# A change to a kernel

A Trainium2 kernel in raw Bass. Each change is traced through the code before it is run; then its result is given, and at the end why.

## The inputs

The reference program's inputs, by name, type and shape:

~~~text
L0_attn_x: float32 [4, 512, 128]
L0_attn_Wq: float32 [128, 128]
L0_attn_bq: float32 [128]
L0_attn_Wk: float32 [128, 128]
L0_attn_bk: float32 [128]
L0_attn_Wv: float32 [128, 256]
L0_attn_bv: float32 [256]
L0_attn_Wg: float32 [128, 256]
L0_attn_bg: float32 [256]
L0_attn_Wo: float32 [256, 128]
L0_attn_bo: float32 [128]
L0_ffn_wqkv: float32 [2, 128, 1536]
L0_ffn_q_scale: float32 [2, 64]
L0_ffn_k_scale: float32 [2, 64]
L0_ffn_wo: float32 [2, 512, 128]
L0_ffn_ln_g: float32 [2, 128]
L0_ffn_ln_b: float32 [2, 128]
L0_ffn_w1: float32 [2, 128, 682]
L0_ffn_b1: float32 [2, 682]
L0_ffn_w2: float32 [2, 341, 128]
L0_ffn_b2: float32 [2, 128]
L1_attn_Wk: float32 [128, 128]
L1_attn_Wq: float32 [128, 128]
L1_attn_Wv: float32 [128, 128]
L1_attn_Wo: float32 [128, 128]
L1_attn_bo: float32 [128]
L1_attn_kln_g: float32 [8]
L1_attn_kln_b: float32 [8]
L1_attn_qln_g: float32 [8]
L1_attn_qln_b: float32 [8]
L1_ffn_w1_w: float32 [512, 128]
L1_ffn_w1_s: float32 [512]
L1_ffn_w2_w: float32 [512, 128]
L1_ffn_w2_s: float32 [512]
L1_ffn_h1_w: float32 [512, 512]
L1_ffn_h1_s: float32 [512]
L1_ffn_h2_w: float32 [512, 512]
L1_ffn_h2_s: float32 [512]
L1_ffn_w3_w: float32 [128, 512]
L1_ffn_w3_s: float32 [128]
~~~

## The kernel

This version passes the check below. Parts that the changes do not touch are left out, as marked.

~~~python
from contextlib import ExitStack
import concourse.bass as bass
from concourse import mybir
ALU = mybir.AluOpType
ACT = mybir.ActivationFunctionType
F32 = mybir.dt.float32
F32R = mybir.dt.float32r
I32 = mybir.dt.int32
BF16 = mybir.dt.bfloat16
AX = mybir.AxisListType.X
P = 128
S = 512
NT = 4
G = 8
D = 128
H1, K1, V1 = 16, 8, 16
H2, D2, WIN = 8, 64, 64
HID = 341
KB = [128, 128, 85]
H3, D3 = 16, 8
EPS = 1e-5
def offsets(parts):
    at, out = 0, {}
    for name, width in parts:
        out[name] = (at, width)
        at += width
    return out, at
WEIGHTS, WEIGHTS_WIDTH = offsets(
# ... lines 29 to 33 left out
WEIGHT_CUTS = [0, WEIGHTS["wo1"][0], WEIGHTS["qkv2_0"][0], WEIGHTS["qkv2_1"][0], WEIGHTS["f1"][0], WEIGHTS_WIDTH]
ROWS, ROWS_WIDTH = offsets(
    [("bvg1", 512), ("bo1", D), ("b2_0", D), ("b2_1", D), ("bo3", D), ("s3", D),
     ("g3", 256), ("b3", 256), ("qs0", 256), ("qs1", 256)])
CONSTS, CONSTS_WIDTH = offsets(
# ... lines 39 to 42 left out
MASKS_WIDTH = 2 * P
CONST_CUTS = [0, CONSTS["rot1"][0], CONSTS["band_first"][0], CONSTS_WIDTH]
ROW_CUTS = [0, ROWS["b2_0"][0], ROWS_WIDTH]
def build(nc, x, wts, rows, consts, out):
    with ExitStack() as ctx:
        def sb(name, shape, dt=F32):
            return ctx.enter_context(nc.sbuf_tensor(name, shape, dt))
        def sem(name):
            return ctx.enter_context(nc.semaphore(name))
        W = sb("weights", [P, WEIGHTS_WIDTH])
        R = sb("rowconsts", [P, ROWS_WIDTH])
        C = sb("consts_sb", [P, CONSTS_WIDTH])
# ... lines 55 to 65 left out
        qS = sb("q_strips", [P, 2, S], F32R)
        qS2 = sb("q_strips_shifted", [P, 2, S], F32R)
        kS = sb("k_strips", [P, 3, S], F32R)
# ... lines 69 to 71 left out
        ARENA = 21200
        STAGING = 19600
        arena = sb("arena", [P, ARENA])
        def carve(sizes):
            offs, end = offsets(sizes)
            assert end <= ARENA, end
            return {k: arena[:, a:a + w] for k, (a, w) in offs.items()}
        def w_(name):
            a, n = WEIGHTS[name]
            return W[:, a:a + n]
        def r_(name):
            a, n = ROWS[name]
            return R[:, a:a + n]
        def c_(name):
            a, n = CONSTS[name]
            return C[:, a:a + n]
        ident = c_("ident")
        VW = H1 * (V1 + 1)
# ... lines 90 to 111 left out
        VA = H2 * (D2 + 1)
# ... lines 113 to 136 left out
        QS = a3["QS"].rearrange("p (g h r) -> p g h r", g=G, h=H3)
        KS = a3["KS"].rearrange("p (g h r) -> p g h r", g=G, h=H3)
# ... lines 139 to 149 left out
        h04 = a4["h0"].rearrange("p (b k s) -> p b k s", b=2, k=4)
        h14 = a4["h1"].rearrange("p (b k s) -> p b k s", b=2, k=4)
# ... lines 152 to 154 left out
        banks = ctx.enter_context(nc.psum_tensor("bank", [P, 8 * 512], F32))
        psum = [banks[:, 512 * i:512 * i + 512] for i in range(8)]
        def pair_view(i):
            return banks[:, 1024 * i:1024 * i + 1024].rearrange("p (h j) -> p h j", h=2)
# ... lines 159 to 169 left out
        def counter(name):
            s = sem(name)
            cleared.append(s)
            return s
# ... lines 174 to 208 left out
        (pe_f1, pe_f2, silu_ready, h0_ready, pe_h1, h1_ready, pe_h2, h2_ready, pe_w3, z4_scaled, out_ready) = (
            counter(n) for n in ("pe_f1", "pe_f2", "silu_ready", "h0_ready", "pe_h1", "h1_ready", "pe_h2",
                                 "h2_ready", "pe_w3", "z4_scaled", "out_ready"))
        place = {}
        last = [None] * 8
        turn = [0]
        def take(pe, key, until, bank=None):
            if bank is None:
                bank = turn[0] % 7
                turn[0] += 1
            for s, v in last[bank] or []:
                pe.wait_ge(s, v)
            last[bank] = until
            place[key] = bank
            return psum[bank]
        def held(key):
            return psum[place[key]]
        def hn_seen(n):
            l, g = divmod(n, G)
            return (2 + G) * l + 2 + g + 1
        def retention_end(eng):
            eng.drain().then_inc(retention_done, 1)
            eng.wait_ge(retention_done, 4)
        def pair_end(eng, it):
            eng.drain().then_inc(arrived, 1)
            eng.wait_ge(go, it + 1)
            eng.sem_inc(settle)
        A_GROUPS = [[(3, 0)], [(0, 0), (2, P)], [(1, 0)]]
        B_GROUPS = [[(0, 0)], [(1, 0), (3, 3 * P)], [(2, 0)]]
        NF = 6
        LAST = NF * G
        def fill_of(f):
            return f // NF, f % NF // 2, f % 2
        def b_fill_at(f):
            i = f - NF - 2
            return i if 0 <= i < LAST else None
        Q2_AT = {NF * (u + 1) + 1: u for u in range(G)}
        Q_AT = {NF * u + 3: u + 1 for u in range(G - 1)}
        K_AT = {NF * u + 4: u + 1 for u in range(G - 1)}
        V_AT = {NF * (u + 1) + 2 + 2 * i + 1 + 2: (u, i) for u in range(G) for i in range(3)}
        OUT_AT = {NF * (u + 1) + 10: u for u in range(G)}
        HEADS_AT = {NF * (u + 1) + 11: u for u in range(G)}
        WEIGHTED_AT = {NF * (u + 1) + 12: u for u in range(G)}
        PROJECT_AT = {1: 4, 2: 5, 5: 6, 6: 7}
        STATS_AT = {2: 4, 3: 5, 6: 6, 7: 7}
        SCALE_AT = {9: 4, 10: 5, 11: 6, 12: 7}
        HIGH_AT = {10: 4, 11: 5, 12: 6, 13: 7}
        LOW_AT = {12: 4, 13: 5, 14: 6, 15: 7}
        GATHER_AT = NF * 6 + 2
        FINISH_AT = {NF * 7: 0, NF * 7 + 2: 1, NF * 7 + 3: 2, NF * 7 + 4: 3}
        FINISHED_AT = {f + 1: g for f, g in FINISH_AT.items()}
        END = max(WEIGHTED_AT) + 1
        vS_count, total = {}, [0] * 4
        for n in range(2 * G):
            total[n % 4] += 16
            vS_count[n] = total[n % 4]
            if n % NT < NT - 1:
                total[(n + 1) % 4] += 16
        FIRST_TILES = (0,)
        LN1, LN2, LN3, LN4 = 0, 8, 32, 40
        def tile(t):
            return slice(1 + t * P, 1 + (t + 1) * P)
        block = ctx.enter_context(nc.Block())
        @block.tensor
        def _(pe):
            def transposes(bank, sources, n=None):
                for i, src in enumerate(sources):
                    mm = pe.transpose(bank[:, i * P:(i + 1) * P], src, ident)
                return mm
            def features(c, b, ready, count):
                bank = take(pe, ("xT", c), [(xT_ready, c + 1)])
                pe.wait_ge(ready, count)
                transposes(bank, [xM[:, 4 * b + t, :] for t in range(NT)]).then_inc(pe_xT, 1)
            def retention():
                for b in range(2):
                    features(b, b, x_first[b], 16)
                for b in range(2):
                    pe.wait_ge(loaded[0], 16)
                    pe.wait_ge(xT_ready, b + 1)
                    for kind in range(4):
                        i = 4 * b + kind
                        bank = take(pe, ("qk1", i), [(qk1_scaled, i + 1)])
                        pe.matmul(bank[:], w_("qk1")[:, kind * P:(kind + 1) * P], hT[:, b, 1:S + 1],
                                  start=True, stop=True).then_inc(pe_qk1, 1)
                    for t in range(NT):
                        g = 4 * b + t
# ... lines 295 to 300 left out
                def scores(g):
                    b, t = divmod(g, NT)
                    for c in range(4):
                        pe.wait_ge(qx_ready, 4 * g + c + 1)
                        bank = take(pe, ("sc", g, c), [(PT1_ready, 4 * g + c + 1)])
                        pe.matmul(bank[:], kT1[:, b, t * P:(t + 1) * P], qx1[g % 2][:, 4 * c:4 * c + 4, :],
                                  start=True, stop=True).then_inc(pe_sc, 1)
# ... lines 308 to 328 left out
                def project(g):
                    pe.wait_ge(loaded[1], 16)
                    pe.wait_ge(y_ready, g + 1)
                    bank = take(pe, ("yT", g), [(yT_ready, g + 1)])
                    transposes(bank, [y1[:, g % 2, 0:P], y1[:, g % 2, P:2 * P]]).then_inc(pe_yT, 1)
                    bank = take(pe, ("wo1", g), [(z1_ready, g + 1)])
                    pe.wait_ge(yT_ready, g + 1)
                    for k in range(2):
                        mm = pe.matmul(bank[:, 0:P], yT1[:, g % 2, k * P:(k + 1) * P],
                                       w_("wo1")[:, k * P:(k + 1) * P], start=(k == 0), stop=(k == 1))
                    mm.then_inc(pe_wo1, 1)
# ... lines 340 to 460 left out
            def widen(l, b, kb):
                i, K = 3 * (2 * l + b) + kb, KB[kb]
                pe.wait_ge(hT_ready, 4 * l + 2 + b + 1)
                for name, at, done, until in (("wg", HID, pe_wg, gel_ready), ("wa", 0, pe_wa, hh_ready)):
                    bank = take(pe, (name, i), [(until, i + 1)])
                    pe.matmul(bank[0:K, :], w_(f"w1_{l}")[:, at + kb * P:at + kb * P + K],
                              hT[:, b, 1:S + 1], start=True, stop=True).then_inc(done, 1)
            def normed(l, g):
                n = G * l + g
                b, t = divmod(g, NT)
                i = 4 * l + 2 + b
                if t == 0:
                    take(pe, ("hT", i), [(hT_ready, i + 1)], bank=7)
                pe.wait_ge(hn_ready, n + 1)
                mm = pe.transpose(held(("hT", i))[:, t * P:(t + 1) * P], hn2[:, g % 2, :], ident)
                mm.then_inc(pe_hT, 1)
            def causal():
                filled = [0]
                def project(g, bank):
                    b, t = divmod(g, NT)
                    bank = take(pe, ("qkv3", g), [(v3_ready, g + 1)], bank=bank)
                    pe.matmul(bank[:, 0:384], hT[:, b, tile(t)], w_("qkv3"), start=True, stop=True)\
                        .then_inc(pe_qkv3, 1)
                def features3(b):
                    bank = take(pe, ("xT", 2 + b), [(xT_ready, 2 + b + 1)], bank=6)
                    pe.wait_ge(xM_ready, G + NT * (b + 1))
                    transposes(bank, [xM[:, 4 * b + t, :] for t in range(NT)]).then_inc(pe_xT, 1)
                def strip_sources(src, u):
                    b, quad = divmod(u, 4)
                    return [src[:, 4 * b + t, 4 * quad:4 * quad + 4, :].rearrange("p h r -> p (h r)")
                            for t in range(NT)]
                def q_strips(u):
                    pe.wait_ge(strips_ready, NT * (u // 4 + 1))
                    bank = take(pe, ("qS", u), [(qS_ready, u + 1)], bank=6)
                    transposes(bank, strip_sources(QS, u)).then_inc(pe_qS, 1)
                def k_strips(u):
                    bank = take(pe, ("kS", u), [(kS_ready, u + 1)], bank=6)
                    transposes(bank, strip_sources(KS, u)).then_inc(pe_kS, 1)
                def shifted_strips(u):
                    pe.wait_ge(negmax_ready, u + 1)
                    bank = take(pe, ("qS2", u), [(qS2_ready, u + 1)], bank=6)
                    transposes(bank, strip_sources(QS, u)).then_inc(pe_qS2, 1)
                def next_pair(key, until):
                    i = filled[0] % 3
                    filled[0] += 1
                    for n in range(2):
                        take(pe, (key, n), until, bank=2 * i + n)
                    place[key] = i
                    return i
                def masked(bank, col, table):
                    return pe.matmul(bank[:, col:col + P], ident_bf[:], masks_bf[:, table, :],
                                     start=False, stop=True, skip_group_check=True)
                def fill_a(f):
                    u, group, p = fill_of(f)
                    if f % NF == 0:
                        pe.wait_ge(qS_ready, u + 1)
                        pe.wait_ge(kS_ready, u + 1)
                    i = next_pair(("A", f), [(mx_ready, f + 1)])
                    for n in range(2):
                        h = 2 * p + n
                        rows = slice(32 * h, 32 * h + 32)
                        for t, at in A_GROUPS[group]:
                            pe.matmul(psum[2 * i + n][:, at:at + (t + 1) * P], qS[rows, u % 2, t * P:(t + 1) * P],
                                      kS[rows, u % 3, 0:(t + 1) * P], start=(at == 0), stop=False,
                                      skip_group_check=True)
                    for n in range(2):
                        for t, at in A_GROUPS[group]:
                            mm = masked(psum[2 * i + n], at + t * P, 0)
                    mm.then_inc(pe_A, 1)
                def fill_b(f):
                    u, group, p = fill_of(f)
                    if f % NF == 0:
                        pe.wait_ge(qS2_ready, u + 1)
                    i = next_pair(("B", f), [(E_ready, f + 1)])
                    for n in range(2):
                        h = 2 * p + n
                        rows = slice(32 * h, 32 * h + 32)
                        for t, at in B_GROUPS[group]:
                            pe.matmul(psum[2 * i + n][:, at:at + (NT - t) * P], kS[rows, u % 3, t * P:(t + 1) * P],
                                      qS2[rows, u % 2, t * P:S], start=(at == 0), stop=False, skip_group_check=True)
                    for n in range(2):
                        for t, at in B_GROUPS[group]:
                            mm = masked(psum[2 * i + n], at, 1)
                    mm.then_inc(pe_B, 1)
                def values(u, group):
                    b, quad = divmod(u, 4)
                    if group == 0:
                        take(pe, ("o3", u), [(oS_ready, u + 1)], bank=7)
                        pe.wait_ge(v3_ready, NT * (b + 1))
                    pe.wait_ge(E_ready, NF * u + 2 * group + 2)
                    for t, at in B_GROUPS[group]:
                        for h in range(4):
                            mm = pe.matmul(psum[7][32 * h:32 * h + 32, t * P:S], vp[:, 4 * b + t, 4 * quad + h, :],
                                           PT3[group][:, h, at:at + (NT - t) * P],
                                           start=(t == 0), stop=(t == 2), skip_group_check=True)
                    mm.then_inc(pe_V, 1)
                def head_outputs(u):
                    bank = take(pe, ("oS", u), [(oN_ready, u + 1)], bank=6)
                    pe.wait_ge(oS_ready, u + 1)
                    transposes(bank, [oS3[:, t * P:(t + 1) * P] for t in range(NT)]).then_inc(pe_oS, 1)
                def gather(b):
                    pe.wait_ge(oN_ready, 4 * (b + 1))
                    bank = take(pe, ("oN", b), [(oNT_ready, b + 1)], bank=6)
                    transposes(bank, [oN3[:, 4 * b + t, :, :].rearrange("p h d -> p (h d)") for t in range(NT)])\
                        .then_inc(pe_oN, 1)
                def finish(g, bank):
                    b, t = divmod(g, NT)
                    pe.wait_ge(oNT_ready, b + 1)
                    bank = take(pe, ("wo3", g), [(z3_ready, g + 1)], bank=bank)
                    pe.matmul(bank[:, 0:P], hT[:, b, tile(t)], w_("wo3"), start=True, stop=True).then_inc(pe_wo3, 1)
                pe.wait_ge(centred3, 1)
                features3(0)
                pe.wait_ge(xT_ready, 3)
                for g in range(NT):
                    project(g, g)
                q_strips(0)
                k_strips(0)
                for f in range(END):
                    if f < LAST:
                        fill_a(f)
                    if f == 0:
                        features3(1)
                    if f in PROJECT_AT:
                        pe.wait_ge(xT_ready, 4)
                        project(PROJECT_AT[f], 6)
                    if f in Q2_AT:
                        shifted_strips(Q2_AT[f])
                    if b_fill_at(f) is not None:
                        fill_b(b_fill_at(f))
                    if f in V_AT:
                        values(*V_AT[f])
                    if f in HEADS_AT:
                        head_outputs(HEADS_AT[f])
                    if f in Q_AT:
                        q_strips(Q_AT[f])
                    if f in K_AT:
                        k_strips(K_AT[f])
                    if f == GATHER_AT:
                        gather(0)
                    if f in FINISH_AT:
                        finish(FINISH_AT[f], 6)
                gather(1)
                for g in range(NT, G):
                    finish(g, g - NT)
            def mlp():
                for b in range(2):
                    features(4 + b, b, xM_ready, 2 * G + NT * (b + 1))
                for b in range(2):
                    pe.wait_ge(xT_ready, 4 + b + 1)
                    for k in range(4):
                        i = 4 * b + k
                        for name, done, until in (("f1", pe_f1, silu_ready), ("f2", pe_f2, h0_ready)):
                            bank = take(pe, (name, i), [(until, i + 1)])
                            pe.matmul(bank[:], w_(name)[:, k * P:(k + 1) * P], hT[:, b, 1:S + 1],
                                      start=True, stop=True).then_inc(done, 1)
                def hidden(name, src, have, done, until, b):
                    pe.wait_ge(have, 4 * (b + 1))
                    for k in range(4):
                        i = 4 * b + k
                        bank = take(pe, (name, i), [(until, i + 1)])
                        for c in range(4):
                            mm = pe.matmul(bank[:], w_(name)[:, 512 * c + k * P:512 * c + (k + 1) * P],
                                           src[:, b, c, :], start=(c == 0), stop=(c == 3))
                        mm.then_inc(done, 1)
                def narrow(b):
                    pe.wait_ge(h2_ready, 4 * (b + 1))
                    for t in range(NT):
                        g = NT * b + t
                        bank = take(pe, ("w3", g), [(z4_scaled, g + 1)])
                        for c in range(4):
                            mm = pe.matmul(bank[:, 0:P], h04[:, b, c, t * P:(t + 1) * P],
                                           w_("w3")[:, c * P:(c + 1) * P], start=(c == 0), stop=(c == 3))
                        mm.then_inc(pe_w3, 1)
                for b in range(2):
                    hidden("h1", h04, h0_ready, pe_h1, h1_ready, b)
                for b in range(2):
                    hidden("h2", h14, h1_ready, pe_h2, h2_ready, b)
                    if b == 1:
                        narrow(0)
                narrow(1)
            pe.wait_ge(consts_loaded[0], 16)
            with pe.Fori(0, 2) as it:
                retention()
                retention_end(pe)
                pe.wait_ge(consts_loaded[2], 16)
# ... lines 646 to 659 left out
        def _(dve):
            steps = [0]
            def link(ins):
                steps[0] += 1
                ins.then_inc(dve_step, 1)
                dve.wait_ge(dve_step, steps[0])
            def norm_stats(k, parts):
                for i, part in enumerate(parts):
                    link(dve.bn_stats(stats[:, 6 * i:6 * i + 6], part))
                link(dve.bn_aggr(meanvar[:, k % 4, :], stats[:, 0:6 * len(parts)]))
                dve.tensor_scalar(vareps[:, k % 4:k % 4 + 1], meanvar[:, k % 4, 1:2], EPS, None, ALU.add)\
                    .then_inc(var_ready, 1)
            def norm_apply(k, dst, src):
                dve.wait_ge(rstd_ready, k + 1)
                return dve.tensor_scalar(dst, src, meanvar[:, k % 4, 0:1], rstd[:, k % 4:k % 4 + 1],
                                         ALU.subtract, ALU.mult)
# ... lines 676 to 698 left out
                def masked(g):
                    if g >= 2:
                        dve.wait_ge(pe_o1, g - 1)
                    for c in range(4):
                        dve.wait_ge(pe_sc, 4 * g + c + 1)
                        dve.tensor_tensor(PT1[:, g % 2, 4 * c:4 * c + 4, :],
                                          held(("sc", g, c))[:].rearrange("p (h j) -> p h j", h=4),
                                          c_("causal1").unsqueeze(1).to_broadcast([P, 4, P]), ALU.mult)\
                            .then_inc(PT1_ready, 1)
# ... lines 708 to 743 left out
                def gated(g):
                    dve.wait_ge(grstd_ready, g + 1)
                    dve.wait_ge(cg_ready, g + 1)
                    if g >= 2:
                        dve.wait_ge(pe_yT, g - 1)
                    dve.tensor_tensor(y1[:, g % 2, :].rearrange("p (h d) -> p h d", h=H1), cg1[:, g % 2],
                                      grstd1[:, g % 2, :].unsqueeze(2).to_broadcast([P, H1, V1]), ALU.mult)\
                        .then_inc(y_ready, 1)
                def residual(g):
                    dve.wait_ge(pe_wo1, g + 1)
                    dve.wait_ge(xb1_ready, 1)
                    if g >= 2:
                        dve.wait_ge(xM_ready, g - 1)
                    dve.tensor_tensor(z1[:, g % 2, :], held(("wo1", g))[:, 0:P], xi[:, g, :], ALU.add)\
                        .then_inc(z1_ready, 1)
                    dve.wait_ge(z1_ready, g + 1)
                    norm_stats(LN1 + g, [z1[:, g % 2, :]])
# ... lines 761 to 791 left out
            def gated_hidden(l, b, kb):
                i, K = 3 * (2 * l + b) + kb, KB[kb]
                dve.wait_ge(gel_ready, i + 1)
                dve.wait_ge(pe_wa, i + 1)
                dve.scalar_tensor_tensor(out=hh2[0:K, b, kb, :], in0=held(("wa", i))[0:K, :],
                                         scalar=w_(f"b1_{l}")[0:K, kb:kb + 1], in1=gel2[0:K, i % 2, :],
                                         op0=ALU.add, op1=ALU.mult).then_inc(hh_ready, 1)
# ... lines 799 to 805 left out
                def shifted_stats(g):
                    n = G * l + g
                    dve.wait_ge(pe_hs, n + 1)
                    if n >= 2:
                        dve.wait_ge(pe_hT, hn_seen(n - 2))
                    dve.tensor_copy(hn2[:, g % 2, 64:P], held(("hs", n))[:, 0:64]).then_inc(hs_kept, 1)
                    dve.wait_ge(hs_kept, n + 1)
                    dve.wait_ge(xa_ready, n + 1)
                    norm_stats(first + g, [xi[:, g, 0:64], hn2[:, g % 2, 64:P]])
                def shifted_normed(g):
                    norm_apply(first + g, hn2[:, g % 2, 0:64], xi[:, g, 0:64])
                    norm_apply(first + g, hn2[:, g % 2, 64:P], hn2[:, g % 2, 64:P]).then_inc(hn_ready, 1)
# ... lines 818 to 909 left out
            def centre_weights():
                qk = w_("qkv3")[:, 0:256].rearrange("p (h d) -> p h d", h=32)
                mean = a2["rn"].unsqueeze(2)
                link(dve.tensor_reduce(a2["rn"], qk, AX, ALU.add))
                link(dve.tensor_scalar(mean, mean, 1.0 / D3, None, ALU.mult))
                dve.tensor_tensor(qk, qk, mean.to_broadcast([P, 32, D3]), ALU.subtract).then_inc(centred3, 1)
            def causal():
                def stats3(g):
                    dve.wait_ge(sq3_ready, g + 1)
                    ss = a3["ss"]
                    dve.tensor_reduce(ss, sq3[:, g % 2], AX, ALU.add).then_inc(ss3_read, 1)
                    dve.wait_ge(ss3_read, g + 1)
                    link(dve.tensor_scalar(var3[:, g % NT, :], ss, 1.0 / D3, EPS, ALU.mult, ALU.add))
                def roots():
                    v, y = a3["z"][:, 0:128], a3["rs"]
                    half, t = a3["z"][:, 128:256], a3["t"]
                    link(dve.tensor_single_scalar(y.bitcast(I32), v.bitcast(I32), 1, ALU.arith_shift_right))
                    link(dve.tensor_scalar(y.bitcast(I32), y.bitcast(I32), -1.0, float(0x5F3759DF),
                                           ALU.mult, ALU.add))
                    link(dve.tensor_scalar(half, v, -0.5, None, ALU.mult))
                    for _ in range(4):
                        link(dve.tensor_tensor(t, y, y, ALU.mult))
                        link(dve.tensor_tensor(t, t, half, ALU.mult))
                        link(dve.scalar_tensor_tensor(out=y, in0=t, scalar=1.5, in1=y, op0=ALU.add, op1=ALU.mult))
                def scale(g):
                    dve.wait_ge(cen3_ready, g + 1)
                    n, flat = cen3[:, g % NT], cen3[:, g % NT].rearrange("p h d -> p (h d)")
                    ins = dve.tensor_tensor(n, n, rs3[:, g % NT, :].unsqueeze(2).to_broadcast([P, 32, D3]), ALU.mult)
                    if g < NT:
                        link(ins)
                        link(dve.tensor_tensor(flat, flat, gb3[:, 0:256], ALU.mult))
                        dve.tensor_tensor(flat, flat, gb3[:, 256:512], ALU.add).then_inc(affine3, 1)
                    else:
                        ins.then_inc(scaled3, 1)
                def low(g):
                    dve.wait_ge(hi_placed, g + 1)
                    n = cen3[:, g % NT]
                    if g == 0:
                        dve.wait_ge(strips_blank, 2)
                    dve.tensor_tensor(QS[:, g, :, 16:24], n[:, 0:16, :], QS[:, g, :, 0:8], ALU.subtract)
                    dve.tensor_tensor(KS[:, g, :, 8:16], n[:, 16:32, :], KS[:, g, :, 0:8], ALU.subtract)\
                        .then_inc(strips_ready, 1)
                def maxima(f):
                    u, group, p = fill_of(f)
                    dve.wait_ge(pe_A, f + 1)
                    scores = pair_view(place["A", f])
                    for t, at in A_GROUPS[group]:
                        ins = dve.tensor_reduce(mx3[:, u % 2, t, 2 * p:2 * p + 2], scores[:, :, at:at + (t + 1) * P],
                                                AX, ALU.max)
                    ins.then_inc(mx_ready, 1)
                def negated(u):
                    b, quad = divmod(u, 4)
                    dve.wait_ge(mx_ready, NF * (u + 1))
                    mx = mx3[:, u % 2]
                    if u:
                        dve.wait_ge(negmax_ready, u)
                    neg = neg3[:].bitcast(F32).rearrange("p (t h) -> p t h", t=NT)
                    link(dve.tensor_scalar(neg3[:].rearrange("p (t h) -> p t h", t=NT), mx, -1.0, None, ALU.mult))
                    dst = QS[:, 4 * b:4 * b + 4, 4 * quad:4 * quad + 4, :]
                    dve.tensor_copy(dst[:, :, :, 24], neg)
                    dve.scalar_tensor_tensor(out=dst[:, :, :, 25], in0=mx, scalar=-1.0, in1=neg,
                                             op0=ALU.mult, op1=ALU.subtract).then_inc(negmax_ready, 1)
                def weighted(u):
                    b, quad = divmod(u, 4)
                    dve.wait_ge(pe_oS, u + 1)
                    o = held(("oS", u))[:].rearrange("p (t h r) -> p t h r", t=NT, h=4)
                    link(dve.reciprocal(r3[:], o[:, :, :, D3]))
                    dve.tensor_tensor(oN3[:, 4 * b:4 * b + 4, 4 * quad:4 * quad + 4, :], o[:, :, :, 0:D3],
                                      r3[:].unsqueeze(3).to_broadcast([P, NT, 4, D3]), ALU.mult)\
                        .then_inc(oN_ready, 1)
                def finish(g):
                    dve.wait_ge(pe_wo3, g + 1)
                    dve.wait_ge(xb3_ready, 1)
                    if g >= 2:
                        dve.wait_ge(xM_ready, 2 * G + g - 1)
                    dve.tensor_tensor(z3[:, g % 2, :], held(("wo3", g))[:, 0:P], xi[:, g, :], ALU.add)\
                        .then_inc(z3_ready, 1)
                    dve.wait_ge(z3_ready, g + 1)
                    norm_stats(LN3 + g, [z3[:, g % 2, :]])
                    if g >= 1:
                        norm_apply(LN3 + g - 1, xM[:, g - 1, :], z3[:, (g - 1) % 2, :]).then_inc(xM_ready, 1)
                for g in range(NT):
                    stats3(g)
                roots()
                for g in range(NT):
                    scale(g)
                for g in range(NT):
                    low(g)
                for f in range(END):
                    if f < LAST:
                        maxima(f)
                        if f % NF == NF - 1:
                            negated(f // NF)
                    if f in STATS_AT:
                        stats3(STATS_AT[f])
                        if STATS_AT[f] == G - 1:
                            roots()
                    if f in SCALE_AT:
                        scale(SCALE_AT[f])
                    if f in LOW_AT:
                        low(LOW_AT[f])
                    if f in WEIGHTED_AT:
                        weighted(WEIGHTED_AT[f])
                    if f in FINISHED_AT:
                        finish(FINISHED_AT[f])
                for g in range(NT, G):
                    finish(g)
                norm_apply(LN3 + G - 1, xM[:, G - 1, :], z3[:, (G - 1) % 2, :]).then_inc(xM_ready, 1)
            def mlp():
                for i in range(2 * 4):
                    b, k = divmod(i, 4)
                    dve.wait_ge(silu_ready, i + 1)
                    dve.wait_ge(pe_f2, i + 1)
                    dve.scalar_tensor_tensor(out=h04[:, b, k, :], in0=held(("f2", i))[:],
                                             scalar=w_("s4")[:, 4 + k:5 + k], in1=silu4[:, i % 2, :],
                                             op0=ALU.mult, op1=ALU.mult).then_inc(h0_ready, 1)
                for g in range(G):
                    dve.wait_ge(pe_w3, g + 1)
                    dve.tensor_tensor(t4[:, g % 2, :], held(("w3", g))[:, 0:P], r_("s3"), ALU.mult)\
                        .then_inc(z4_scaled, 1)
                    dve.wait_ge(z4_scaled, g + 1)
                    if g >= 2:
                        dve.wait_ge(out_ready, g - 1)
                    link(dve.tensor_tensor(z4[:, g % 2, :], t4[:, g % 2, :], xM[:, g, :], ALU.add))
                    norm_stats(LN4 + g, [z4[:, g % 2, :]])
                    if g >= 1:
                        norm_apply(LN4 + g - 1, xi[:, g - 1, :], z4[:, (g - 1) % 2, :]).then_inc(out_ready, 1)
                norm_apply(LN4 + G - 1, xi[:, G - 1, :], z4[:, (G - 1) % 2, :]).then_inc(out_ready, 1)
# ... lines 1038 to 1052 left out
        def _(act):
            def evac(dst, src):
                return act.activation(dst, src, ACT.Copy)
            def features(c, b):
                act.wait_ge(pe_xT, c + 1)
                evac(hT[:, b, 1:S + 1], held(("xT", c))[:]).then_inc(xT_ready, 1)
# ... lines 1059 to 1155 left out
            def normed_features(l, b):
                i = 4 * l + 2 + b
                act.wait_ge(pe_hT, (2 + G) * l + 2 + NT * (b + 1))
                act.activation(hT[:, b, 1:S + 1], held(("hT", i))[:], ACT.Identity,
                               bias=w_(f"ln2_{l}")[:, 1:2], scale=w_(f"ln2_{l}")[:, 0:1]).then_inc(hT_ready, 1)
# ... lines 1161 to 1171 left out
            def causal():
                def projected(g):
                    act.wait_ge(pe_qkv3, g + 1)
                    bank = held(("qkv3", g))
                    if g >= NT:
                        act.wait_ge(strips_ready, g - NT + 1)
                    evac(cen3[:, g % NT].rearrange("p h d -> p (h d)"), bank[:, 0:256]).then_inc(cen3_ready, 1)
                    if g >= 2:
                        act.wait_ge(ss3_read, g - 1)
                    act.activation(sq3[:, g % 2].rearrange("p h d -> p (h d)"), bank[:, 0:256], ACT.Square)\
                        .then_inc(sq3_ready, 1)
                    evac(vp[:, g, :, 0:D3], bank[:, 256:384].rearrange("p (h d) -> p h d", h=H3))\
                        .then_inc(v3_ready, 1)
                def place_high(g):
                    act.wait_ge(affine3, g + 1)
                    n = cen3[:, g % NT]
                    evac(QS[:, g, :, 0:8].bitcast(F32R), n[:, 0:16, :])
                    evac(QS[:, g, :, 8:16].bitcast(F32R), n[:, 0:16, :])
                    evac(KS[:, g, :, 0:8].bitcast(F32R), n[:, 16:32, :])
                    evac(KS[:, g, :, 16:24].bitcast(F32R), n[:, 16:32, :]).then_inc(hi_placed, 1)
                def gather(b):
                    act.wait_ge(pe_oN, b + 1)
                    evac(hT[:, b, 1:S + 1], held(("oN", b))[:]).then_inc(oNT_ready, 1)
                def q_strips(u):
                    act.wait_ge(pe_qS, u + 1)
                    if u >= 2:
                        act.wait_ge(pe_A, NF * (u - 1))
                    evac(qS[:, u % 2, :], held(("qS", u))[:]).then_inc(qS_ready, 1)
                def k_strips(u):
                    act.wait_ge(pe_kS, u + 1)
                    if u >= 3:
                        act.wait_ge(pe_B, NF * (u - 2))
                    evac(kS[:, u % 3, :], held(("kS", u))[:]).then_inc(kS_ready, 1)
                def shifted_strips(u):
                    act.wait_ge(pe_qS2, u + 1)
                    if u >= 2:
                        act.wait_ge(pe_B, NF * (u - 1))
                    evac(qS2[:, u % 2, :], held(("qS2", u))[:]).then_inc(qS2_ready, 1)
                def weights(f):
                    u, group, p = fill_of(f)
                    act.wait_ge(pe_B, f + 1)
                    if u:
                        act.wait_ge(pe_V, 3 * (u - 1) + group + 1)
                    wide = 512 if group < 2 else 256
                    act.activation(PT3[group][:, 2 * p:2 * p + 2, 0:wide], pair_view(place["B", f])[:, :, 0:wide],
                                   ACT.Exp).then_inc(E_ready, 1)
                def head_outputs(u):
                    act.wait_ge(pe_V, 3 * (u + 1))
                    if u:
                        act.wait_ge(pe_oS, u)
                    evac(oS3, psum[7][:]).then_inc(oS_ready, 1)
                features(2, 0)
                act.wait_ge(strips_blank, 2)
                for g in range(NT):
                    projected(g)
                for g in range(NT):
                    place_high(g)
                q_strips(0)
                k_strips(0)
                for f in range(END):
                    if f == 0:
                        features(3, 1)
                    if f in STATS_AT:
                        projected(STATS_AT[f])
                    if f in HIGH_AT:
                        place_high(HIGH_AT[f])
                    if f in Q2_AT:
                        shifted_strips(Q2_AT[f])
                    if b_fill_at(f) is not None:
                        weights(b_fill_at(f))
                    if f in OUT_AT:
                        head_outputs(OUT_AT[f])
                    if f in Q_AT:
                        q_strips(Q_AT[f])
                    if f in K_AT:
                        k_strips(K_AT[f])
                    if f == GATHER_AT:
                        gather(0)
                gather(1)
            def mlp():
                for b in range(2):
                    features(4 + b, b)
                for i in range(2 * 4):
                    act.wait_ge(pe_f1, i + 1)
                    if i >= 2:
                        act.wait_ge(h0_ready, i - 1)
                    act.activation(silu4[:, i % 2, :], held(("f1", i))[:], ACT.Silu,
                                   scale=w_("s4")[:, i % 4:i % 4 + 1]).then_inc(silu_ready, 1)
                for name, dst, done, ready, at in (("h1", h14, pe_h1, h1_ready, 8), ("h2", h04, pe_h2, h2_ready, 12)):
                    for i in range(2 * 4):
                        b, k = divmod(i, 4)
                        act.wait_ge(done, i + 1)
                        act.activation(dst[:, b, k, :], held((name, i))[:], ACT.Gelu,
                                       scale=w_("s4")[:, at + k:at + k + 1]).then_inc(ready, 1)
            act.dma_start(W[:, 0:WEIGHT_CUTS[1]], wts[:, 0:WEIGHT_CUTS[1]]).then_inc(loaded[0], 16)
            act.dma_start(C[:, CONST_CUTS[1]:CONST_CUTS[2]], consts[:, CONST_CUTS[1]:CONST_CUTS[2]])\
# ... lines 1268 to 1283 left out
            def root(k):
                pool.wait_ge(var_ready, k + 1)
                pool.tensor_tensor(rstd[:, k % 4:k % 4 + 1], vareps[:, k % 4:k % 4 + 1], neghalf[:], ALU.pow)\
                    .then_inc(rstd_ready, 1)
# ... lines 1288 to 1426 left out
def _layout(inp):
    import numpy as np
    f = {k: np.asarray(v) for k, v in inp.items()}
    def swap(a):
        return a.reshape(a.shape[:-1] + (-1, 2))[..., ::-1].reshape(a.shape)
    def blocks(a):
        return a.reshape(-1, P, a.shape[-1]).transpose(1, 0, 2).reshape(P, -1)
    def padded(a):
        n = -(-a.shape[0] // P) * P
        return np.concatenate([a, np.zeros((n - a.shape[0],) + a.shape[1:], a.dtype)])
    def cols(*vs):
        return np.stack(vs, axis=1)
# ... lines 1439 to 1457 left out
    def halves(a):
        return np.concatenate([a[32:], a[:32]])
    r = {"bvg1": np.concatenate([f["L0_attn_bv"], f["L0_attn_bg"]]), "bo1": f["L0_attn_bo"],
         "b2_0": f["L0_ffn_b2"][0], "b2_1": f["L0_ffn_b2"][1], "bo3": f["L1_attn_bo"], "s3": f["L1_ffn_w3_s"],
         "g3": np.concatenate([np.tile(f["L1_attn_qln_g"], H3), np.tile(f["L1_attn_kln_g"], H3)]),
         "b3": np.concatenate([np.tile(f["L1_attn_qln_b"], H3), np.tile(f["L1_attn_kln_b"], H3)])}
# ... lines 1464 to 1466 left out
    rows = np.ascontiguousarray(np.concatenate([r[n] for n in ROWS])[None, :])
# ... lines 1468 to 1494 left out
    scale = base[None, :].astype(np.float64) ** ((pos - S // 2) / float(WIN // 2))[:, None]
    scale = np.concatenate([scale, scale], 1)
# ... lines 1497 to 1508 left out
def kernel(**inputs):
    import concourse.bacc as bacc
    from concourse.bass_utils import run_bass_kernel_spmd
    arrays = _layout(inputs)
    nc = bacc.Bacc("TRN2", target_bir_lowering=False, num_devices=1)
    args = [nc.dram_tensor(f"{n}_dram", a.shape, F32, kind="ExternalInput").ap() for n, a in arrays.items()]
    out = nc.dram_tensor("out_dram", arrays["x"].shape, F32, kind="ExternalOutput").ap()
    build(nc, *args, out)
    r = run_bass_kernel_spmd(nc, [{f"{n}_dram": a for n, a in arrays.items()}], core_ids=[0])
    return r.results[0]["out_dram"]
~~~

## The check

Each version is built for the chip and then run in the instruction-level simulator with its race detector on. The run must end, and the outputs must be finite and agree with the reference within bounds. A version can fail by a data race, a semaphore race, a deadlock, NaN or inf, wrong values, a read of memory that it has not written, or a refusal by the build. The simulator fills memory that was never written with NaN and refuses most reads of bytes that still belong to an earlier tile.

## Change 1, to the kernel above

~~~diff
--- before.py
+++ after.py
@@ -235,29 +235,33 @@
             eng.sem_inc(settle)
         A_GROUPS = [[(3, 0)], [(0, 0), (2, P)], [(1, 0)]]
         B_GROUPS = [[(0, 0)], [(1, 0), (3, 3 * P)], [(2, 0)]]
-        NF = 6
-        LAST = NF * G
+        NG = 3
+        NF = 2 * NG
+        STEPS = NG * G
+        LAG = NG + 1
         def fill_of(f):
             return f // NF, f % NF // 2, f % 2
-        def b_fill_at(f):
-            i = f - NF - 2
-            return i if 0 <= i < LAST else None
-        Q2_AT = {NF * (u + 1) + 1: u for u in range(G)}
-        Q_AT = {NF * u + 3: u + 1 for u in range(G - 1)}
-        K_AT = {NF * u + 4: u + 1 for u in range(G - 1)}
-        V_AT = {NF * (u + 1) + 2 + 2 * i + 1 + 2: (u, i) for u in range(G) for i in range(3)}
-        OUT_AT = {NF * (u + 1) + 10: u for u in range(G)}
-        HEADS_AT = {NF * (u + 1) + 11: u for u in range(G)}
-        WEIGHTED_AT = {NF * (u + 1) + 12: u for u in range(G)}
-        PROJECT_AT = {1: 4, 2: 5, 5: 6, 6: 7}
-        STATS_AT = {2: 4, 3: 5, 6: 6, 7: 7}
-        SCALE_AT = {9: 4, 10: 5, 11: 6, 12: 7}
-        HIGH_AT = {10: 4, 11: 5, 12: 6, 13: 7}
-        LOW_AT = {12: 4, 13: 5, 14: 6, 15: 7}
-        GATHER_AT = NF * 6 + 2
-        FINISH_AT = {NF * 7: 0, NF * 7 + 2: 1, NF * 7 + 3: 2, NF * 7 + 4: 3}
-        FINISHED_AT = {f + 1: g for f, g in FINISH_AT.items()}
-        END = max(WEIGHTED_AT) + 1
+        def fills_a(s):
+            return (2 * s, 2 * s + 1) if s < STEPS else ()
+        def fills_b(s):
+            i = s - LAG
+            return (2 * i, 2 * i + 1) if 0 <= i < STEPS else ()
+        Q2_AT = {NG * (u + 1): u for u in range(G)}
+        Q_AT = {NG * u + 1: u + 1 for u in range(G - 1)}
+        K_AT = {NG * u + 2: u + 1 for u in range(G - 1)}
+        V_AT = {NG * u + LAG + 1 + i: (u, i) for u in range(G) for i in range(NG)}
+        OUT_AT = {NG * u + LAG + NG: u for u in range(G)}
+        HEADS_AT = {NG * u + LAG + NG + 1: u for u in range(G)}
+        WEIGHTED_AT = HEADS_AT
+        PROJECT_AT = {0: (4, 5), 2: (6, 7)}
+        STATS_AT = {1: (4, 5), 3: (6, 7)}
+        SCALE_AT = {4: (4, 5), 5: (6, 7)}
+        HIGH_AT = {5: (4, 5), 6: (6, 7)}
+        LOW_AT = {6: (4, 5), 7: (6, 7)}
+        GATHER_AT = NG * 3 + LAG + NG + 2
+        FINISH_AT = {GATHER_AT + 1 + g: g for g in range(NT)}
+        FINISHED_AT = {s + 1: g for s, g in FINISH_AT.items()}
+        END = max(HEADS_AT) + 1
         vS_count, total = {}, [0] * 4
         for n in range(2 * G):
             total[n % 4] += 16
@@ -510,38 +514,42 @@
                 def masked(bank, col, table):
                     return pe.matmul(bank[:, col:col + P], ident_bf[:], masks_bf[:, table, :],
                                      start=False, stop=True, skip_group_check=True)
-                def fill_a(f):
-                    u, group, p = fill_of(f)
-                    if f % NF == 0:
-                        pe.wait_ge(qS_ready, u + 1)
-                        pe.wait_ge(kS_ready, u + 1)
-                    i = next_pair(("A", f), [(mx_ready, f + 1)])
-                    for n in range(2):
-                        h = 2 * p + n
-                        rows = slice(32 * h, 32 * h + 32)
-                        for t, at in A_GROUPS[group]:
-                            pe.matmul(psum[2 * i + n][:, at:at + (t + 1) * P], qS[rows, u % 2, t * P:(t + 1) * P],
-                                      kS[rows, u % 3, 0:(t + 1) * P], start=(at == 0), stop=False,
-                                      skip_group_check=True)
-                    for n in range(2):
-                        for t, at in A_GROUPS[group]:
-                            mm = masked(psum[2 * i + n], at + t * P, 0)
-                    mm.then_inc(pe_A, 1)
-                def fill_b(f):
-                    u, group, p = fill_of(f)
-                    if f % NF == 0:
-                        pe.wait_ge(qS2_ready, u + 1)
-                    i = next_pair(("B", f), [(E_ready, f + 1)])
-                    for n in range(2):
-                        h = 2 * p + n
-                        rows = slice(32 * h, 32 * h + 32)
-                        for t, at in B_GROUPS[group]:
-                            pe.matmul(psum[2 * i + n][:, at:at + (NT - t) * P], kS[rows, u % 3, t * P:(t + 1) * P],
-                                      qS2[rows, u % 2, t * P:S], start=(at == 0), stop=False, skip_group_check=True)
-                    for n in range(2):
-                        for t, at in B_GROUPS[group]:
-                            mm = masked(psum[2 * i + n], at, 1)
-                    mm.then_inc(pe_B, 1)
+                def first_pass(fills):
+                    for f in fills:
+                        u, group, p = fill_of(f)
+                        if f % NF == 0:
+                            pe.wait_ge(qS_ready, u + 1)
+                            pe.wait_ge(kS_ready, u + 1)
+                        i = next_pair(("A", f), [(mx_ready, f + 1)])
+                        for n in range(2):
+                            rows = slice(64 * p + 32 * n, 64 * p + 32 * n + 32)
+                            for t, at in A_GROUPS[group]:
+                                pe.matmul(psum[2 * i + n][:, at:at + (t + 1) * P], qS[rows, u % 2, t * P:(t + 1) * P],
+                                          kS[rows, u % 3, 0:(t + 1) * P], start=(at == 0), stop=False,
+                                          skip_group_check=True)
+                    for f in fills:
+                        u, group, p = fill_of(f)
+                        for n in range(2):
+                            for t, at in A_GROUPS[group]:
+                                mm = masked(psum[2 * place["A", f] + n], at + t * P, 0)
+                        mm.then_inc(pe_A, 1)
+                def second_pass(fills):
+                    for f in fills:
+                        u, group, p = fill_of(f)
+                        if f % NF == 0:
+                            pe.wait_ge(qS2_ready, u + 1)
+                        i = next_pair(("B", f), [(E_ready, f + 1)])
+                        for n in range(2):
+                            rows = slice(64 * p + 32 * n, 64 * p + 32 * n + 32)
+                            for t, at in B_GROUPS[group]:
+                                pe.matmul(psum[2 * i + n][:, at:at + (NT - t) * P], kS[rows, u % 3, t * P:(t + 1) * P],
+                                          qS2[rows, u % 2, t * P:S], start=(at == 0), stop=False, skip_group_check=True)
+                    for f in fills:
+                        u, group, p = fill_of(f)
+                        for n in range(2):
+                            for t, at in B_GROUPS[group]:
+                                mm = masked(psum[2 * place["B", f] + n], at, 1)
+                        mm.then_inc(pe_B, 1)
                 def values(u, group):
                     b, quad = divmod(u, 4)
                     if group == 0:
@@ -575,30 +583,28 @@
                     project(g, g)
                 q_strips(0)
                 k_strips(0)
-                for f in range(END):
-                    if f < LAST:
-                        fill_a(f)
-                    if f == 0:
+                for s in range(END):
+                    first_pass(fills_a(s))
+                    if s == 0:
                         features3(1)
-                    if f in PROJECT_AT:
+                    for g in PROJECT_AT.get(s, ()):
                         pe.wait_ge(xT_ready, 4)
-                        project(PROJECT_AT[f], 6)
-                    if f in Q2_AT:
-                        shifted_strips(Q2_AT[f])
-                    if b_fill_at(f) is not None:
-                        fill_b(b_fill_at(f))
-                    if f in V_AT:
-                        values(*V_AT[f])
-                    if f in HEADS_AT:
-                        head_outputs(HEADS_AT[f])
-                    if f in Q_AT:
-                        q_strips(Q_AT[f])
-                    if f in K_AT:
-                        k_strips(K_AT[f])
-                    if f == GATHER_AT:
+                        project(g, 6)
+                    if s in Q2_AT:
+                        shifted_strips(Q2_AT[s])
+                    second_pass(fills_b(s))
+                    if s in V_AT:
+                        values(*V_AT[s])
+                    if s in Q_AT:
+                        q_strips(Q_AT[s])
+                    if s in HEADS_AT:
+                        head_outputs(HEADS_AT[s])
+                    if s in K_AT:
+                        k_strips(K_AT[s])
+                    if s == GATHER_AT:
                         gather(0)
-                    if f in FINISH_AT:
-                        finish(FINISH_AT[f], 6)
+                    if s in FINISH_AT:
+                        finish(FINISH_AT[s], 6)
                 gather(1)
                 for g in range(NT, G):
                     finish(g, g - NT)
@@ -613,9 +619,9 @@
                             bank = take(pe, (name, i), [(until, i + 1)])
                             pe.matmul(bank[:], w_(name)[:, k * P:(k + 1) * P], hT[:, b, 1:S + 1],
                                       start=True, stop=True).then_inc(done, 1)
-                def hidden(name, src, have, done, until, b):
+                def wide(name, src, have, done, until, b, ks):
                     pe.wait_ge(have, 4 * (b + 1))
-                    for k in range(4):
+                    for k in ks:
                         i = 4 * b + k
                         bank = take(pe, (name, i), [(until, i + 1)])
                         for c in range(4):
@@ -632,11 +638,11 @@
                                            w_("w3")[:, c * P:(c + 1) * P], start=(c == 0), stop=(c == 3))
                         mm.then_inc(pe_w3, 1)
                 for b in range(2):
-                    hidden("h1", h04, h0_ready, pe_h1, h1_ready, b)
-                for b in range(2):
-                    hidden("h2", h14, h1_ready, pe_h2, h2_ready, b)
-                    if b == 1:
-                        narrow(0)
+                    wide("h1", h04, h0_ready, pe_h1, h1_ready, b, range(4))
+                wide("h2", h14, h1_ready, pe_h2, h2_ready, 0, range(4))
+                wide("h2", h14, h1_ready, pe_h2, h2_ready, 1, range(0, 2))
+                narrow(0)
+                wide("h2", h14, h1_ready, pe_h2, h2_ready, 1, range(2, 4))
                 narrow(1)
             pe.wait_ge(consts_loaded[0], 16)
             with pe.Fori(0, 2) as it:
@@ -927,7 +933,7 @@
                     link(dve.tensor_scalar(y.bitcast(I32), y.bitcast(I32), -1.0, float(0x5F3759DF),
                                            ALU.mult, ALU.add))
                     link(dve.tensor_scalar(half, v, -0.5, None, ALU.mult))
-                    for _ in range(4):
+                    for _ in range(3):
                         link(dve.tensor_tensor(t, y, y, ALU.mult))
                         link(dve.tensor_tensor(t, t, half, ALU.mult))
                         link(dve.scalar_tensor_tensor(out=y, in0=t, scalar=1.5, in1=y, op0=ALU.add, op1=ALU.mult))
@@ -995,23 +1001,23 @@
                     scale(g)
                 for g in range(NT):
                     low(g)
-                for f in range(END):
-                    if f < LAST:
+                for s in range(END):
+                    for f in fills_a(s):
                         maxima(f)
                         if f % NF == NF - 1:
                             negated(f // NF)
-                    if f in STATS_AT:
-                        stats3(STATS_AT[f])
-                        if STATS_AT[f] == G - 1:
+                    for g in STATS_AT.get(s, ()):
+                        stats3(g)
+                        if g == G - 1:
                             roots()
-                    if f in SCALE_AT:
-                        scale(SCALE_AT[f])
-                    if f in LOW_AT:
-                        low(LOW_AT[f])
-                    if f in WEIGHTED_AT:
-                        weighted(WEIGHTED_AT[f])
-                    if f in FINISHED_AT:
-                        finish(FINISHED_AT[f])
+                    for g in SCALE_AT.get(s, ()):
+                        scale(g)
+                    for g in LOW_AT.get(s, ()):
+                        low(g)
+                    if s in WEIGHTED_AT:
+                        weighted(WEIGHTED_AT[s])
+                    if s in FINISHED_AT:
+                        finish(FINISHED_AT[s])
                 for g in range(NT, G):
                     finish(g)
                 norm_apply(LN3 + G - 1, xM[:, G - 1, :], z3[:, (G - 1) % 2, :]).then_inc(xM_ready, 1)
@@ -1228,24 +1234,24 @@
                     place_high(g)
                 q_strips(0)
                 k_strips(0)
-                for f in range(END):
-                    if f == 0:
+                for s in range(END):
+                    if s == 0:
                         features(3, 1)
-                    if f in STATS_AT:
-                        projected(STATS_AT[f])
-                    if f in HIGH_AT:
-                        place_high(HIGH_AT[f])
-                    if f in Q2_AT:
-                        shifted_strips(Q2_AT[f])
-                    if b_fill_at(f) is not None:
-                        weights(b_fill_at(f))
-                    if f in OUT_AT:
-                        head_outputs(OUT_AT[f])
-                    if f in Q_AT:
-                        q_strips(Q_AT[f])
-                    if f in K_AT:
-                        k_strips(K_AT[f])
-                    if f == GATHER_AT:
+                    for g in STATS_AT.get(s, ()):
+                        projected(g)
+                    for g in HIGH_AT.get(s, ()):
+                        place_high(g)
+                    if s in Q2_AT:
+                        shifted_strips(Q2_AT[s])
+                    for f in fills_b(s):
+                        weights(f)
+                    if s in Q_AT:
+                        q_strips(Q_AT[s])
+                    if s in K_AT:
+                        k_strips(K_AT[s])
+                    if s in OUT_AT:
+                        head_outputs(OUT_AT[s])
+                    if s == GATHER_AT:
                         gather(0)
                 gather(1)
             def mlp():
~~~

### Trace

1. The hunks in order.
   - Hunk 1, schedule tables: steps `s` replace fills `f`. `NG = 3`, `NF = 6`, `STEPS = 24`, `LAG = 4`. Projections are now listed in twos: `PROJECT_AT = {0: (4, 5), 2: (6, 7)}`, `STATS_AT = {1: (4, 5), 3: (6, 7)}`.
   - Hunk 2, `first_pass`/`second_pass`: two fills opened together, masks after both. Touches PSUM pairs 0 to 2 (banks 0 to 5), `pe_A`, `pe_B`, `mx_ready`, `E_ready`.
   - Hunk 3, PE loop: bank 6 users regrouped, and `q_strips` now precedes `head_outputs`.
   - Hunks 4 and 5, `hidden` becomes `wide` with `ks`; `narrow(0)` sits between halves of "h2" for b = 1.
   - Hunk 6, `roots`: three Newton rounds in place of four.
   - Hunk 7, DVE loop: two maxima per step, lists for stats, scale and low.
   - Hunk 8, ACT loop: lists; `q_strips` and `k_strips` before `head_outputs`.

2. PSUM pair rotation. Takes run A0 A1, A2 A3, and so on, then four a step from s = 4, modulo 3. At s = 4 the order is A8, A9, B0, B1 (take indices 8, 9, 10, 11), on pairs 2, 0, 1, 2. B1 reuses the pair of A8 and waits `mx_ready` 9. A8 was masked and counted in `first_pass(4)` before that wait, so DVE can meet it. At s = 5, A10 (index 12) reuses A9's pair, A11 reuses B0's and waits `E_ready` 1, B2 reuses B1's, B3 reuses A10's. Could a pass need a pair that it still holds unmasked? Two consecutive indices modulo 3 never coincide, and the third previous index is always in an earlier pass or an already signalled one. This closes at `i = filled[0] % 3`.

3. Masks. `place["A", f]` is written in `next_pair` by `place[key] = i`, and the mask loop reads it in the same pass. The two fills lie in different pairs, so the `start=(at == 0)` of the second fill clears bits in other banks only; the Trainium skill's PSUM page limits the clear to the one 2 KiB bank. The partial sums of the first fill survive until their masks.

4. Strip buffers. `qS[:, u % 2]` is rewritten after `act.wait_ge(pe_A, NF * (u - 1))`; for u = 2 that is 6, the end of unit 0. `kS[:, u % 3]` for u = 3 waits `pe_B` 6, the end of unit 0's second pass at s = 2 + 4 = 6, while `k_strips(3)` comes at s = 8. `qS2` for u = 2 waits `pe_B` 6 at s = 9. All these counts arrive earlier in PE's program than the steps that need them.

5. Bank 6, by hand from the prologue. `features3(0)`, `q_strips(0)`, `k_strips(0)` leave `last[6] = [(kS_ready, 1)]`. PE step 0: `first_pass((0, 1))`, then `features3(1)` takes bank 6 until `xT_ready` 4. `project(4, 6)` takes it until `v3_ready` 5. `project(5, 6)` then waits for `v3_ready` 5.
   ACT runs `features(3, 1)` at step 0 and finds no Q, K or B work there. At step 1 it runs `projected(4)`, which needs `pe_qkv3` 5, `strips_ready` 1 and `ss3_read` 3, all available from the prologue and `project(4)`. So `v3_ready` reaches 5 and PE goes on. Step 0 is live.

6. Step 1. PE issues fills 2 and 3; A3 reuses A0's pair after `mx_ready` 1, which DVE gives in its step 0. `q_strips(1)` takes bank 6 after `v3_ready` 6, from ACT's `projected(5)`. ACT's `q_strips(1)` follows and gives `qS_ready` 2. DVE's `stats3(4)` and `stats3(5)` get their `sq3_ready` counts. Step 1 is live.

7. Step 2 on PE. `first_pass((4, 5))` proceeds. `project(6, 6)` waits `qS_ready` 2, available, and sets `last[6] = [(v3_ready, 7)]`. `project(7, 6)` calls `take`, which emits `pe.wait_ge(v3_ready, 7)`. Who raises `v3_ready` to 7? Only `projected(g)` increments it in the printed lines, once per group, so the seventh increment is `projected(6)`. `STATS_AT` puts that at ACT step 3.

8. What does ACT do before its step 3? At step 2, `K_AT = {NG * u + 2: u + 1 ...}` contains 2 mapped to 1, so ACT calls `k_strips(1)` and executes `act.wait_ge(pe_kS, 2)`. The first count of `pe_kS` came from `k_strips(0)`. The second comes from PE's `k_strips(1)`, which in PE's loop stands in step 2 after the `for g in PROJECT_AT.get(s, ())` loop, hence after `project(7, 6)`.

9. The cycle is therefore closed: PE stands at `v3_ready >= 7` ahead of its `k_strips(1)`; ACT stands at `pe_kS >= 2` ahead of `projected(6)`. Each engine's waits sit in its own instruction stream in program order, so neither can be passed. DVE cannot help, as it increments neither semaphore. In the earlier version `project(7)` came at f = 6 and ACT's `projected(6)` also at f = 6, with `k_strips(1)` at f = 4 on both sides, so the wait was met.

10. Could a leftover count meet either wait? Both thresholds are for the first trip of the `Fori`, where the counters start without earlier increments. The out-of-view lines of `causal` on PE, ACT and DVE are not in question, since the loops and these functions are printed in full.

11. Remaining places. Three Newton rounds from the 0x5F3759DF seed take a relative error near 2e-3 to about 5e-6, then below fp32 resolution; the third suffices. In `mlp`, `narrow(0)` waits `h2_ready` 4, raised by ACT from the first four "h2" banks already issued, and reads `h04[:, 0]`; the halves for b = 1 write `h04[:, 1]`. No wait there points forward.

12. Weighing. The step 2 cycle is met on every schedule, during the first causal pass, before any output of that layer. No data race was found on the way to it. The forecast is a deadlock between PE's second projection of step 2 and ACT's `k_strips(1)`.

Verdict before the run: it deadlocks (chance of passing: 3 in 100).

### Result

The version deadlocked.

~~~text
DeadlockException: Deadlock detected!
simulate(): machine quiescent with 34 timeline(s) still parked — deadlock:
  core 0 I-2174: parked on SemWait { wait: SyncWait { sync_type: semaphore, id: 203, ant_name: Some("v3_ready"), wait_mode: sem_ge_imm, wait_value: Some(7), wait_reg: None }, receive_overhead_ns: 29 }
  core 0 I-4950: parked on SemWait { wait: SyncWait { sync_type: semaphore, id: 212, ant_name: Some("pe_A"), wait_mode: sem_ge_imm, wait_value: Some(7), wait_reg: None }, receive_overhead_ns: 7 }
  core 0 I-6160: parked on SemWait { wait: SyncWait { sync_type: semaphore, id: 209, ant_name: Some("pe_kS"), wait_mode: sem_ge_imm, wait_value: Some(2), wait_reg: None }, receive_overhead_ns: 8 }
[cut]
~~~

## Trying a fix

Step 9 found it: PE parks on `v3_ready` 7, ACT on `pe_kS` 2; DVE's `pe_A` 7 follows. `STATS_AT` must drain groups 6, 7 at step 2. Likewise, at steps 20 and 23, `weighted` precedes the `finish` that frees bank 6 for `head_outputs`.

~~~diff
--- before.py
+++ after.py
@@ -255,5 +255,5 @@
         WEIGHTED_AT = HEADS_AT
         PROJECT_AT = {0: (4, 5), 2: (6, 7)}
-        STATS_AT = {1: (4, 5), 3: (6, 7)}
+        STATS_AT = {1: (4, 5), 2: (6, 7)}
         SCALE_AT = {4: (4, 5), 5: (6, 7)}
         HIGH_AT = {5: (4, 5), 6: (6, 7)}
@@ -1015,8 +1015,8 @@
                     for g in LOW_AT.get(s, ()):
                         low(g)
+                    if s in FINISHED_AT:
+                        finish(FINISHED_AT[s])
                     if s in WEIGHTED_AT:
                         weighted(WEIGHTED_AT[s])
-                    if s in FINISHED_AT:
-                        finish(FINISHED_AT[s])
                 for g in range(NT, G):
                     finish(g)
~~~

ACT now reaches `projected(6)` and `projected(7)` before `k_strips(1)`; their `ss3_read` 5 and 6 come from DVE step 1. At step 20 `finish(0)` needs only PE step 19 and gives `z3_ready` 1 before `weighted(4)` waits for `pe_oS` 5; step 23 is alike. `roots` moves to step 2, after the linked early scales. The main risk is left-out Pool code or a race that the deadlock hid; a pass is likely. Chance of passing: 85 in 100.

The patched version passed the check.

The run confirms the two edits together (not run on a chip); neither was tested alone, and no run showed the step 20 or 23 wait. By the code they remove the cycle at step 2 and those at steps 20 and 23, giving up one step of slack between `project` and `projected` for groups 6 and 7. "must drain" is too strong: moving `PROJECT_AT`'s second pair to step 3 would also break the first cycle. "needs only PE step 19" leaves out `dve.wait_ge(xb3_ready, 1)`, whose increment is in left-out lines. "step 23 is alike" leaves out that `finish(3)` also waits for `xM_ready` 18, which DVE's own `finish(2)` gives at step 22 after a wait for Pool's `rstd_ready`; the Pool loop is left out.

## Why change 1 failed

The deciding rule comes from the code: each engine executes its own waits in order, so the call that frees a bank may not stand behind a wait that only the bank's next user, or a call behind that user on its engine, satisfies. Before the change, `k_strips(1)` at f = 4 came ahead of `project(7)` and `projected(6)`, both at f = 6. The same rule covers the second fault. Before the change, `weighted(4)` at f = 42 also stood ahead of DVE's `finish(0)` at 43, but PE's `head_outputs(4)` at 41 took bank 6 before PE's `finish(0)` at 42; and DVE's `finish(3)` at 47 stood ahead of `weighted(5)` at 48. A chip would hang too; the Trainium skill's hang-debugging page names unsatisfiable semaphore waits as a cause.

The trace in hindsight. Steps 7 to 9 decided it, and they hold. Liveness of steps 0 and 1 is supported, since PE reached the parked wait of step 2. Step 11 reviewed the remaining places without setting DVE's `weighted` and `finish` against the bank 6 takes of steps 20 and 23, so it missed the second cycle that the first one hid. Its Newton figures hold as the errors left by the first, second and third rounds, not with 2e-3 as the error of the seed itself; three rounds suffice. The patched version passes with the three Newton rounds, the split `wide` calls and the pair rotation kept.

To carry over. When a schedule is regrouped into coarser steps and a PSUM bank is shared by several producers, list, step by step, each bank's reuse wait on the producing engine against the position of the releasing call on the consuming engine, including the other calls that stand before it. Carry the list to the last step, since a first deadlock can hide later ones.
